# A change to a kernel

A Trainium2 kernel in raw Bass. Each change is traced through the code before it is run; then its result is given, and at the end why.

## The inputs

From the reference program:

~~~python
kernel_name = 'mk_adj_preln_d2_adj_r2_764b65'
~~~

The reference program's inputs, by name, type and shape:

~~~text
x: float32 [16, 512, 256]
adj: float32 [16, 512, 512]
L0_gnn_W1: float32 [512, 256]
L0_gnn_b1: float32 [512]
L0_gnn_gamma: float32 [512]
L0_gnn_beta: float32 [512]
L0_gnn_W2: float32 [256, 512]
L0_gnn_b2: float32 [256]
L1_gnn_Wv: float32 [256, 256]
L1_gnn_bv: float32 [256]
L1_gnn_aw: float32 [512, 1]
L1_gnn_ab: float32 [1]
L1_gnn_Wk: float32 [3, 256, 256]
L1_gnn_bk: float32 [3, 256]
~~~

## The kernel

This version passes the check below. Parts that the changes do not touch are left out, as marked.

~~~python
from contextlib import ExitStack
import math
import concourse.bass as bass
from concourse import mybir
P = 128
F32 = mybir.dt.float32
F32R = mybir.dt.float32r
I32 = mybir.dt.int32
ALU = mybir.AluOpType
ACT = mybir.ActivationFunctionType
FIRST_WAIT = 13
EPS_LN = 1e-5
EPS_ROW = 1e-12
SLOPE = 0.2
MID = (1.0 + SLOPE) / 2
ARM = (1.0 - SLOPE) / 2
class Step:
    def __init__(self, k4, par, k=None, batches=None):
        self.k4 = k4
        self.par = par
        self.k = k
        have = (lambda d: True) if k is None else (lambda d: 0 <= k + d < batches)
        self.here, self.prev, self.prev2, self.next, self.next2 = (have(d) for d in (0, -1, -2, 1, 2))
def at(s, ahead, tile=3):
    return s.k4 + (4 * ahead + tile + 1)
# ... lines 26 to 29 left out
def wait(eng, sem, value):
    if not isinstance(value, int) or value > 0:
        eng.wait_ge(sem, value)
def run_steps(eng, batches, body, setup=None):
    last = batches - 2
# ... lines 35 to 45 left out
def build(nc, x, adj, adj_t, w1_t, b1, gamma, beta, w2_t, b2, wv_t, bv, aw, ab, wk, bk, out):
    NB, C, D = x.shape
    HID = w1_t.shape[1]
    TI = C // P
    TD = D // P
    TH = HID // P
    assert (TI, TD, TH) == (4, 2, 4) and NB % 2 == 0
    D2 = D + 2
    WX = D2 + 2 * D
    with ExitStack() as ctx:
        def sb(name, shape, dt):
            return ctx.enter_context(nc.sbuf_tensor(name, [P] + shape, dt))
        def sem(name):
            return ctx.enter_context(nc.semaphore(name))
        ps0 = ctx.enter_context(nc.psum_tensor("ps0", [P, 4, 512], F32))
        ps1 = ctx.enter_context(nc.psum_tensor("ps1", [P, 4, 512], F32))
# ... lines 62 to 64 left out
        inc = sb("inc", [2, TI, C], F32R)
        inct = sb("inct", [2, TI, C], F32R)
        w_row = sb("w_row", [C], F32)
        h_f = sb("h_f", [TI, D], F32)
        h_hi = sb("h_hi", [TI, D2], F32R)
        h_lo = sb("h_lo", [TI, D], F32R)
        skip = sb("skip", [2, TI, D], F32)
# ... lines 72 to 75 left out
        xl = sb("xl", [TI, D], F32)
        g_f = xl
        xt_hi = sb("xt_hi", [TI * D], F32R)
        xt_lo = sb("xt_lo", [TI * D], F32R)
# ... lines 80 to 90 left out
        st_x = sb("st_x", [8, 6], F32)
        mv_x = sb("mv_x", [8, 2], F32)
        v_x = sb("v_x", [8], F32)
        minus_half = sb("minus_half", [8], F32)
        rs_x = sb("rs_x", [8], F32)
        nb_x = sb("nb_x", [8], F32)
# ... lines 97 to 101 left out
        landed_0 = sb("landed_0", [1], F32)
        landed_1 = sb("landed_1", [1], F32)
        be_cnt = sb("be_cnt", [TI], F32)
        be = sb("be", [2, TI], F32)
# ... lines 106 to 116 left out
        w2_hi = sb("w2_hi", [TH, D], F32R)
        w2_lo = sb("w2_lo", [TH, D], F32R)
        wk_hi = sb("wk_hi", [TD, WX], F32R)
        wk_lo = sb("wk_lo", [TD, WX], F32R)
        ident = sb("ident", [P], F32)
        b1_row = sb("b1_row", [HID], F32)
        b2_row = sb("b2_row", [D], F32)
        bk_row = sb("bk_row", [D], F32)
        c0_row = sb("c0_row", [D], F32)
        gam_c = sb("gam_c", [TH], F32)
        bet_c = sb("bet_c", [TH], F32)
        aw_c = sb("aw_c", [TD, 2], F32)
        bv_c = sb("bv_c", [TD], F32)
        ab_c = sb("ab_c", [1], F32)
        c_e = sb("c_e", [1], F32)
        w1_f = e_sb[:, 0:TD, :]
        w2_f = e_sb[:, TD:, :].rearrange("p a (b n) -> p (a b) n", n=D)
        w2_c = e_sb[:, 0:TD, :].rearrange("p a (b n) -> p (a b) n", n=D)
        wk_f = y10[:, :, :].rearrange("p (a b) n -> p a (b n)", a=TD)[:, :, 0:WX]
        wv_f = x1[:, 1, 0:TD, :]
        adj_late = r_sb[:, 0:2, :]
        bk_f = x1[:, 0, 0:3, :]
        beta_f = g_f[:, :, 0:P]
        bv_f = g_f[:, 0:TD, P:2 * P]
# ... lines 141 to 143 left out
        ld_w1, ld_w2, ld_w, su_gam = sem("ld_w1"), sem("ld_w2"), sem("ld_w"), sem("su_gam")
        ld_x, ld_a, ld_at, ld_wr, st_out = (sem(n) for n in ("ld_x", "ld_a", "ld_at", "ld_wr", "st_out"))
        ld_x0 = [sem(f"ld_x0_{h}") for h in range(2)]
        su_gb = sem("su_gb")
        ld_a0 = [sem(f"ld_a0_{c}") for c in range(TI)]
# ... lines 149 to 155 stand in the diff
            sem(n) for n in ("pe_m", "pe_u", "pe_z", "pe_nt", "pe_y", "pe_g", "pe_o"))
        pe_xt, pe_y2, pe_si, pe_y10, pe_p, pe_v = (
            sem(n) for n in ("pe_xt", "pe_y2", "pe_si", "pe_y10", "pe_p", "pe_v"))
        ac_hf, ac_m, ac_u, ac_relu, ac_nt, ac_y, ac_g = (
            sem(n) for n in ("ac_hf", "ac_m", "ac_u", "ac_relu", "ac_nt", "ac_y", "ac_g"))
        ac_xl, ac_v, ac_xt, ac_y2, ac_abs, ac_er, ac_exp, ac_a, ac_y10, ac_p = (
            sem(n) for n in ("ac_xl", "ac_v", "ac_xt", "ac_y2", "ac_abs", "ac_er", "ac_exp", "ac_a", "ac_y10", "ac_p"))
        po_xb, h_hi_made, h_lo_made, po_skip, po_out, po_y0, po_plo, po_glo = (
            sem(n) for n in ("po_xb", "h_hi_made", "h_lo_made", "po_skip", "po_out", "po_y0",
                             "po_plo", "po_glo"))
        dv_inc, dv_inct, dv_hw, dv_a, dv_alo = (sem(n) for n in ("dv_inc", "dv_inct", "dv_hw", "dv_a", "dv_alo"))
        dv_bec, dv_be, dv_mlo, dv_ulo, dv_dn, dv_z, dv_ntlo, dv_ylo, dv_g, dv_x1 = (
            sem(n) for n in ("dv_bec", "dv_be", "dv_mlo", "dv_ulo", "dv_dn", "dv_z", "dv_ntlo",
                             "dv_ylo", "dv_g", "dv_x1"))
        dv_stx, dv_st1, dv_mvx, po_rsx, dv_nbx, dv_str, dv_mvr, po_rsr, po_vx, po_vr, su_half = (
            sem(n) for n in ("dv_stx", "dv_st1", "dv_mvx", "po_rsx", "dv_nbx", "dv_str", "dv_mvr", "po_rsr",
                             "po_vx", "po_vr", "su_half"))
# ... lines 173 to 178 left out
        def f32(ap):
            return ap.bitcast(F32)
# ... lines 181 to 195 left out
        def _(sp):
# ... lines 197 to 233 left out
            def step(s):
# ... lines 235 to 261 left out
                if s.next2:
                    wait(sp, dv_inc, at(s, 1))
                    load_adj(s, 2, 0)
                    wait(sp, dv_hw, at(s, 1))
                    load_w_row(s, 2)
            run_steps(sp, NB, step)
            sp.wait_ge(st_out, 16 * (NB - 1 + TI))
        @block.gpsimd
        def _(pool):
            pool.memset(minus_half[:, :], -0.5).then_inc(su_half, 1)
            pool.memset(ln_eps[:, :], math.log(EPS_ROW)).then_inc(su_ones, 1)
            pool.memset(f32(h_hi[:, :, D:D2]), 1.0).then_inc(su_ones, 1)
            pool.memset(tables_in[:, :], 0.0).then_inc(su_ones, 1)
            pool.memset(inv_f, 1.0 / HID).then_inc(su_ones, 1)
            pool.memset(ones_f, 1.0).then_inc(su_pool, 1)
            pool.memset(ident[:, :], 0.0).then_inc(su_pool, 1)
            pool.wait_ge(su_pool, 2)
            pool.affine_select(out=ident[:, :], in_=ident[:, :], compare_op=ALU.not_equal, fill=1.0, base=0,
                               pattern=[[-1, P]], channel_multiplier=1).then_inc(su_pool, 1)
            pool.memset(f32(y2_hi[:, :, D:D2]), 1.0).then_inc(su_pool, 1)
            def rs_of_pair(s, lo_t):
                hi_t = lo_t + 2
                wait(pool, dv_mvx, at(s, 1, hi_t - 1))
                pool.tensor_scalar(v_x[:, lo_t:hi_t], mv_x[:, lo_t:hi_t, 1], EPS_LN, 1.0, ALU.add,
                                   ALU.mult).then_inc(po_vx, 2)
# ... lines 287 to 292 stand in the diff
                pool.tensor_scalar(v_x[:, lo_t:hi_t], mv_x[:, lo_t:hi_t, 1], EPS_LN, 1.0, ALU.add,
                                   ALU.mult).then_inc(po_vx, 4)
                wait(pool, po_vx, at(s, 1))
                pool.tensor_tensor(rs_x[:, lo_t:hi_t], v_x[:, lo_t:hi_t], minus_half[:, lo_t:hi_t],
                                   ALU.pow).then_inc(po_rsx, 4)
            def h_hi_of(s, t):
                pool.tensor_scalar(h_hi[:, t, 0:D], h_f[:, t, :], 1.0, 0.0, ALU.mult,
                                   ALU.add).then_inc(h_hi_made, 1)
            def h_lo_of(s, t):
                wait(pool, h_hi_made, at(s, 1, t))
                pool.tensor_tensor(h_lo[:, t, :], h_f[:, t, :], f32(h_hi[:, t, 0:D]),
                                   ALU.subtract).then_inc(h_lo_made, 1)
# ... lines 305 to 314 left out
            def h_parts(s):
                if s.next:
                    wait(pool, pe_m, at(s, 0))
# ... lines 318 to 321 left out
            def step(s):
                q, o = s.par, 1 - s.par
                if s.k == -1:
                    pool.wait_ge(su_half, 1)
                    rs_of_pair(s, 0)
                    rs_of_pair(s, 2)
                    for t in range(TI):
# ... lines 329 to 349 stand in the diff
                    for t in range(TI - 1):
                        wait(pool, ac_v, at(s, -2, t))
                        pool.tensor_tensor(x1[:, q, t, :], y10[:, t, D:], x1[:, q, t, :], ALU.add).then_inc(po_out, 1)
                if s.here:
                    wait(pool, dv_mvr, at(s, 0))
                    pool.tensor_scalar(v_r[:, :], mv_r[:, :, 1], EPS_LN, 1.0, ALU.add, ALU.mult).then_inc(po_vr, 4)
                    wait(pool, po_vr, at(s, 0))
                    pool.tensor_tensor(rs_r[:, :], v_r[:, :], minus_half[:, 0:TI], ALU.pow).then_inc(po_rsr, 4)
                if s.prev2 and s.prev:
                    for t in range(TI - 1, TI):
# ... lines 360 to 370 stand in the diff
                if s.here and s.next:
                    for t in range(TI):
                        wait(pool, ac_g, at(s, 0, t))
                        pool.tensor_tensor(g_lo[:, t, :], g_f[:, t, :], f32(g_hi[:, t, :]),
                                           ALU.subtract).then_inc(po_glo, 1)
                if s.k == 0:
# ... lines 377 to 384 stand in the diff
                if s.prev and not s.here:
                    y0_of(s, range(2))
                if s.prev:
                    for t in range(TI):
                        wait(pool, ac_p, at(s, -1, t))
                        pool.tensor_tensor(p_lo[:, t, :], y10[:, t, 0:D], f32(p_hi[:, t, :]),
                                           ALU.subtract).then_inc(po_plo, 1)
                if s.prev and not s.here:
                    y0_of(s, range(2, TI))
                if s.here and not s.next:
                    for h in range(2):
                        pair = slice(TI + 2 * h, TI + 2 * h + 2)
                        pool.wait_ge(dv_vx, h + 1)
                        pool.tensor_tensor(rs_x[:, pair], v_x[:, pair], minus_half[:, pair],
                                           ALU.pow).then_inc(po_rsx, 2)
            def setup():
                pool.wait_ge(dv_dn, TI)
                pool.wait_ge(ld_b2, 16)
# ... lines 403 to 418 stand in the diff
            run_steps(pool, NB, step, setup)
        @block.scalar
        def _(act):
            act.dma_start(gam_c[:, :], gamma).then_inc(ld_gb, 16)
            act.dma_start(bet_c[:, :], beta).then_inc(ld_gb, 16)
            act.dma_start(bv_c[:, :], bv).then_inc(ld_w, 16)
            act.dma_start(aw_c[:, :, :], aw).then_inc(ld_w, 16)
            act.dma_start(ab_c[:, :], rows(ab, 1)).then_inc(ld_w, 16)
# ... lines 427 to 436 left out
            def step(s):
# ... lines 438 to 442 left out
                def x_of(t):
                    if s.prev:
                        if not s.here:
                            wait(act, dv_nbx, at(s, 1, t))
                        elif t == 0:
                            wait(act, dv_nbx, at(s, 1, 1 if s.k == 1 else 3))
                        if t == 0:
                            wait(act, *glo(s, -1))
                        act.activation(xl[:, t, :], x1[:, o, t, :], ACT.Relu, bias=nb_x[:, TI + t:TI + t + 1],
                                       scale=rs_x[:, TI + t:TI + t + 1]).then_inc(ac_xl, 1)
                def relu(t):
                    if s.here:
                        wait(act, dv_z, at(s, 0, t))
                        act.activation(r_sb[:, t, :], r_sb[:, t, :], ACT.Relu).then_inc(ac_relu, 1)
# ... lines 457 to 463 stand in the diff
                            wait(act, dv_nbx, at(s, 1, t + 1))
                        elif t == 0:
                            wait(act, dv_nbx, at(s, 1))
                            wait(act, po_skip, at(s, 0))
                            wait(act, h_lo_made, at(s, 0))
                        act.activation(h_f[:, t, :], xin[:, t, :], ACT.Relu, bias=nb_x[:, t:t + 1],
                                       scale=rs_x[:, t:t + 1]).then_inc(ac_hf, 1)
# ... lines 471 to 474 left out
                def y2_of(t):
                    if s.prev:
                        wait(act, pe_y2, at(s, -1, t))
                        act.activation(y2_hi[:, t, 0:D], ps0[:, (t + 2) % 4, 0:D], ACT.Copy).then_inc(ac_y2, 1)
                def second_step_to_scores():
# ... lines 480 to 488 stand in the diff
                        y2_of(t)
                        h_of(t)
                def to_scores():
# ... lines 492 to 503 left out
                    else:
                        act.wait_ge(su_w2, 1)
                        act.activation(w2_hi[:, :, :], w2_c[:, :, :], ACT.Copy).then_inc(su_w2hi, 1)
                    relu(2)
                    xt_of(0)
# ... lines 509 to 521 stand in the diff
                    relu_v(1)
                    y2_of(0)
# ... lines 524 to 547 left out
                def eps_of_rows():
                    if s.prev:
                        for h in range(2):
                            act.activation(er[:, 2 * h:2 * h + 2], si[:, 2 - 2 * h:4 - 2 * h], ACT.Exp,
                                           bias=ln_eps[:, :], scale=-MID).then_inc(ac_er, 2)
# ... lines 553 to 623 left out
                nt_hi(3)
                hi_of_a(0)
# ... lines 626 to 636 stand in the diff
                    act.activation(wk_hi[:, :, :], wk_f, ACT.Copy).then_inc(su_wkhi, 1)
                    return
# ... lines 639 to 660 left out
        def _(pe):
            def mm(dst, stationary, moving, first, last):
                return pe.matmul(dst, stationary, moving, start=first, stop=last, skip_group_check=True)
            def col(t):
                return slice(t * P, (t + 1) * P)
            pe.wait_ge(su_pool, 3)
            for _ in range(FIRST_WAIT):
                mm(ps1[:, 3, 0:P], ident[:, :], ident[:, :], True, True)
            pe.wait_ge(su_ones, 3)
# ... lines 670 to 676 stand in the diff
                for c in range(TH):
                    last = mm(ps1[:, 3, 0:D], gam_f[:, c, :], w2_f[:, c, :], c == 0, c == TH - 1)
                last.then_inc(su_gam, 1)
            def products_of_weights():
# ... lines 681 to 689 stand in the diff
                q, o = s.par, 1 - s.par
                if s.here:
                    if s.k != 0:
                        wait(pe, dv_inct, at(s, 0))
                    for d in range(TD):
# ... lines 695 to 718 left out
                def v_last():
# ... lines 720 to 724 left out
                    for t in range(TI):
# ... lines 726 to 729 left out
                        for j in range(TI):
                            if t == 0:
                                wait(pe, po_plo, at(s, -2, j))
                            last = mm(ps1[:, t, 0:D], a_hi[:, j, col(t)], p_lo[:, j, :], False, j == TI - 1)
                        last.then_inc(pe_v, 1)
                def p_part(t, j):
# ... lines 736 to 741 stand in the diff
                    v_tile(s, 1, ps1)
                elif s.prev2 and s.prev:
# ... lines 744 to 746 left out
                    wait(pe, dv_x1, at(s, -1, 1))
                    v_tile(s, 2, ps1)
                elif s.prev2:
                    v_last()
                if s.here:
# ... lines 752 to 757 stand in the diff
                            if t == 0 and d == 0 and s.prev2:
                                wait(pe, dv_p, at(s, -2))
                            if s.k == 0 and t == 0:
                                pe.wait_ge(su_w1lo, d + 1)
                            u_hi, u_lo = part_a[:, d, col(t)], part_a[:, TD + d, col(t)]
                            mm(ps0[:, t, :], u_hi, w1_hi[:, d, :], d == 0, False)
                            mm(ps0[:, t, :], u_hi, w1_lo[:, d, :], False, False)
                            last = mm(ps0[:, t, :], u_lo, w1_hi[:, d, :], False, d == TD - 1)
# ... lines 766 to 773 stand in the diff
                        if s.here:
                            wait(pe, dv_z, at(s, 0, t))
                        else:
                            wait(pe, dv_v, at(s, -2, t))
                            wait(pe, ac_xl, at(s, -1, 2 * t + 1))
                        for j in range(2):
                            for d in range(TD):
                                last = pe.transpose(ps0[:, t, col(2 * j + d)], xl[:, 2 * t + j, col(d)],
                                                    ident[:, :])
                        last.then_inc(pe_xt, 2)
                if s.here:
                    v_tile(s, 2, ps1)
                    v_tile(s, 3, ps1)
                elif s.prev2 and s.prev:
                    wait(pe, dv_x1, at(s, -1, 2))
                    v_tile(s, 3, ps1)
                if s.prev:
                    if s.k == 1:
# ... lines 792 to 798 stand in the diff
                            xt = slice((2 * t + d) * P, (2 * t + d + 1) * P)
                            mm(ps0[:, bank, 0:D2], xt_hi[:, xt], wk_hi[:, d, 0:D2], d == 0, False)
                            mm(ps0[:, bank, 0:D2], xt_hi[:, xt], wk_lo[:, d, 0:D2], False, False)
                            last = mm(ps0[:, bank, 0:D2], xt_lo[:, xt], wk_hi[:, d, 0:D2], False, d == TD - 1)
                        last.then_inc(pe_y2, 1)
                def y10_tile(t, parts=range(TD)):
# ... lines 805 to 836 left out
                if s.here:
# ... lines 838 to 840 left out
                    for t in range(TI):
                        wait(pe, ac_relu, at(s, 0, t))
                        for c in range(TH):
                            last = pe.transpose(ps0[:, t, col(c)], r_sb[:, t, col(c)], ident[:, :])
                        last.then_inc(pe_nt, 1)
                y10_tile(2)
                y10_tile(3)
# ... lines 848 to 854 stand in the diff
                            wait(pe, ac_y10, at(s, -1, t))
                        bank = (t + 1) % 4
                        for c in range(TH):
                            mm(ps1[:, bank, 0:D], part_a[:, t, col(c)], w2_hi[:, c, :], c == 0, False)
                            mm(ps1[:, bank, 0:D], part_a[:, t, col(c)], w2_lo[:, c, :], False, False)
                            last = mm(ps1[:, bank, 0:D], part_b[:, t, col(c)], w2_hi[:, c, :], False, c == TH - 1)
                        last.then_inc(pe_y, 1)
# ... lines 862 to 880 stand in the diff
                def g_stage():
                    for t in range(TI):
                        for i in range(TI):
                            if t == 0:
                                wait(pe, dv_ylo, at(s, 0, i))
                            mm(ps1[:, (t + 1) % 4, 0:D], inc[:, q, i, col(t)], part_a[:, i, 0:D], i == 0, False)
                            last = mm(ps1[:, (t + 1) % 4, 0:D], inc[:, q, i, col(t)], part_a[:, i, D:], False,
                                      i == TI - 1)
                        last.then_inc(pe_g, 1)
                def g_last():
                    def part(t, i):
# ... lines 892 to 939 left out
                            last = p_part(t, j)
                        last.then_inc(pe_p, 1)
# ... lines 942 to 948 stand in the diff
                    g_stage()
                    p_stage()
# ... lines 951 to 966 left out
        def _(dve):
            def step(s):
                q, o = s.par, 1 - s.par
                def stats_x(t, ahead):
                    if s.next2 if ahead == 2 else s.next:
                        if s.k == -1:
                            dve.wait_ge(ld_x0[t // 2], 16)
                        elif t == 0:
                            wait(dve, ld_x, dma_at(s, ahead - 1))
                        dve.bn_stats(st_x[:, t, :], xin[:, t, :]).then_inc(dv_stx, 1)
# ... lines 977 to 986 left out
                def incidence(t):
                    if s.next:
                        if s.k == -1:
                            dve.wait_ge(ld_a0[t], 16)
                        elif t % 2 == 0:
                            wait(dve, ld_a, half_at(s, 0, t // 2))
                        if t == 0:
                            wait(dve, pe_g, at(s, -1))
                        dve.tensor_scalar(inc[:, o, t], adj_of(t), 0.0, None,
                                          ALU.not_equal).then_inc(dv_inc, 1)
                def u_lo(d, s=s):
                    if s.here:
                        wait(dve, ac_u, at(s, 0, 2 * d + 1))
                        dve.tensor_tensor(part_a[:, TD + d, :], ps0[:, d, :], f32(part_a[:, d, :]),
                                          ALU.subtract).then_inc(dv_ulo, 2)
# ... lines 1002 to 1004 left out
                def v_out(s, t, ps):
                    if s.prev2:
# ... lines 1007 to 1011 left out
                        dve.scalar_tensor_tensor(y10[:, t, D:], ps[:, t, 0:D], ri[:, s.par, t:t + 1], y10[:, t, D:],
                                                 ALU.mult, ALU.add).then_inc(dv_v, 1)
                        if not s.prev:
                            dve.wait_ge(dv_v, at(s, -2, t))
                            dve.scalar_tensor_tensor(x1[:, q, t, :], y10[:, t, D:], 0.0, x1[:, q, t, :],
                                                     ALU.max, ALU.add).then_inc(dv_out, 1)
# ... lines 1018 to 1024 stand in the diff
                    dve.memset(landed_0[:, :], 0.0)
                    for t in range(lo_t, hi_t):
                        last = dve.bn_aggr(mv_x[:, t, :], st_x[:, t, :])
                    last.then_inc(dv_mvx, hi_t - lo_t)
                def shift_of_x(lo_t, hi_t):
                    wait(dve, po_rsx, at(s, 1, hi_t - 1))
                    dve.scalar_tensor_tensor(nb_x[:, lo_t:hi_t], mv_x[:, lo_t:hi_t, 0], -1.0, rs_x[:, lo_t:hi_t],
                                             ALU.mult, ALU.mult).then_inc(dv_nbx, hi_t - lo_t)
                def norm_x():
                    lo_t, hi_t = (0 if s.next else TI), (2 * TI if s.prev else TI)
                    if s.next:
                        dve.wait_ge(dv_stx, at(s, 1))
# ... lines 1037 to 1060 left out
                def safe_total(s=s):
                    dve.wait_ge(dv_dnt[0], at(s, 0))
                    dve.scalar_tensor_tensor(safe, total, 0.0, neg, ALU.max, ALU.add).then_inc(dv_dnt[1], 4)
                def inverse_total(s=s):
                    dve.wait_ge(dv_dnt[1], at(s, 0))
                    dve.reciprocal(inv, safe).then_inc(dv_dnt[2], 4)
# ... lines 1067 to 1069 left out
                def z_tile(t):
                    if s.here:
                        if t == 0:
                            wait(dve, pe_nt, at(s, -1))
                            dve.wait_ge(dv_dn, at(s, 0))
                        wait(dve, pe_z, at(s, 0, t))
                        dve.scalar_tensor_tensor(r_sb[:, t, :], ps0[:, t, :], dn[:, t:t + 1], b1_row[:, :],
                                                 ALU.mult, ALU.add).then_inc(dv_z, 1)
                def stats_r(t):
                    if s.here:
                        wait(dve, ac_relu, at(s, 0, t))
                        dve.bn_stats(st_r[:, t, :], r_sb[:, t, :]).then_inc(dv_str, 1)
# ... lines 1082 to 1086 left out
                def lo_of_nt(t):
                    if s.here:
                        wait(dve, ac_nt, at(s, 0, t))
                        dve.tensor_tensor(part_b[:, t, :], ps0[:, t, :], f32(part_a[:, t, :]),
                                          ALU.subtract).then_inc(dv_ntlo, 1)
# ... lines 1092 to 1121 left out
                def m_parts():
                    be_tile(0)
                    be_tile(1)
                    m_lo(0)
                    be_tile(2)
                    m_lo(1)
                    be_tile(3)
                    m_lo(2)
                    m_lo(3)
# ... lines 1131 to 1152 left out
                def g_tile(t):
                    wait(dve, pe_g, at(s, 0, t))
                    dve.scalar_tensor_tensor(g_f[:, t, :], ps1[:, (t + 1) % 4, 0:D], be[:, q, t:t + 1],
                                             c0_row[:, :], ALU.mult, ALU.add).then_inc(dv_g, 1)
# ... lines 1157 to 1160 left out
                def inct_of():
                    wait(dve, ld_at, dma_at(s, 0))
                    wait(dve, pe_o, at(s, -1))
                    dve.tensor_scalar(inct[:, o], adjt_sb[:, o], 0.0, None, ALU.not_equal).then_inc(dv_inct, 4)
                def var_of_x1(h):
                    pair = slice(TI + 2 * h, TI + 2 * h + 2)
# ... lines 1167 to 1173 left out
                def x1_tile(t):
                    if t == 0:
                        wait(dve, st_out, dma_at(s, -2))
                        wait(dve, po_skip, at(s, 0))
                    wait(dve, pe_o, at(s, 0, t))
                    dve.scalar_tensor_tensor(x1[:, q, t, :], ps1[:, (t + 1) % 4, 0:D], dn[:, t:t + 1],
                                             skip[:, q, t, :], ALU.mult, ALU.add).then_inc(dv_x1, 1)
                def stats_x1(t):
                    dve.wait_ge(dv_x1, at(s, 0, t))
                    dve.bn_stats(st_x[:, TI + t, :], x1[:, q, t, :]).then_inc(dv_st1, 1)
# ... lines 1184 to 1193 left out
                def h_lo_of(t):
                    wait(dve, ac_hf, at(s, 1, t))
                    wait(dve, h_hi_made, at(s, 1, t))
                    dve.tensor_tensor(h_lo[:, t, :], h_f[:, t, :], f32(h_hi[:, t, 0:D]),
                                      ALU.subtract).then_inc(h_lo_made, 1)
                def first_loads():
                    def inct_tile(t):
                        dve.wait_ge(ld_at0[t], 16)
                        dve.tensor_scalar(inct[:, o, t, :], adjt_sb[:, o, t, :], 0.0, None,
                                          ALU.not_equal).then_inc(dv_inct, 1)
# ... lines 1204 to 1210 left out
                    incidence(0)
                    shift_of_x(2, 4)
                    h_lo_of(0)
                    incidence(1)
                    h_lo_of(1)
                    incidence(2)
                    h_lo_of(2)
# ... lines 1218 to 1234 stand in the diff
                def w1_lo_of(d):
                    dve.wait_ge(su_w1hi, d + 1)
                    dve.tensor_tensor(w1_lo[:, d, :], w1_f[:, d, :], f32(w1_hi[:, d, :]),
                                      ALU.subtract).then_inc(su_w1lo, 1)
                def first_step():
                    opening = Step(-4, 1, -1, NB)
# ... lines 1241 to 1251 left out
                    z_tile(0)
                    z_tile(1)
                    dve.wait_ge(su_gam, 1)
                    dve.wait_ge(su_w1lo, TD)
                    for c in range(TH):
                        last = dve.scalar_tensor_tensor(w2_c[:, c, :], w2_f[:, c, :], gam_c[:, c:c + 1],
# ... lines 1258 to 1320 stand in the diff
                if s.k == 0:
                    first_step()
                    return
                chain = iter(())
                if s.here or s.next:
                    chain = norm_x()
                elif s.prev:
                    for h in range(2):
                        pair = slice(TI + 2 * h, TI + 2 * h + 2)
                        dve.wait_ge(po_rsx, at(s, 1, 2 * h + 1))
                        dve.scalar_tensor_tensor(nb_x[:, pair], mv_x[:, pair, 0], -1.0, rs_x[:, pair], ALU.mult,
                                                 ALU.mult).then_inc(dv_nbx, 2)
                        v_out(s, h, ps0)
                    v_tile(2)
                def opening_of_steps():
# ... lines 1336 to 1357 left out
                        pass
                    v_tile(0)
                    z_tile(0)
# ... lines 1361 to 1384 stand in the diff
                    lo_of_y2(1)
                    incidence(1)
                    lo_of_y2(2)
                    stats_r(3)
                    lo_of_y2(3)
                def shift_of_part(part, made):
                    wait(dve, po_rsx, at(s, 1, made))
                    dve.scalar_tensor_tensor(nb_x[:, part], mv_x[:, part, 0], -1.0, rs_x[:, part],
                                             ALU.mult, ALU.mult).then_inc(dv_nbx, 2)
# ... lines 1394 to 1533 left out
~~~

## The check

Each version is built for the chip and then run in the instruction-level simulator with its race detector on. The run must end, and the outputs must be finite and agree with the reference within bounds. A version can fail by a data race, a semaphore race, a deadlock, NaN or inf, wrong values, a read of memory that it has not written, or a refusal by the build. The simulator fills memory that was never written with NaN and refuses most reads of bytes that still belong to an earlier tile.

## Change 1, to the kernel above

~~~diff
--- before.py
+++ after.py
@@ -149,7 +149,7 @@
         ld_at0 = [sem(f"ld_at0_{c}") for c in range(TI)]
         ld_b2, ld_gb = sem("ld_b2"), sem("ld_gb")
         su_ones, su_pool, su_rows, su_pe, su_c = (sem(n) for n in ("su_ones", "su_pool", "su_rows", "su_pe", "su_c"))
-        su_w2, su_wk = sem("su_w2"), sem("su_wk")
+        su_w2, su_wk, su_bet, su_c0 = sem("su_w2"), sem("su_wk"), sem("su_bet"), sem("su_c0")
         su_w1hi, su_w2hi, su_wkhi = (sem(n) for n in ("su_w1hi", "su_w2hi", "su_wkhi"))
         su_w1lo, su_w2lo, su_wklo = (sem(n) for n in ("su_w1lo", "su_w2lo", "su_wklo"))
         pe_m, pe_u, pe_z, pe_nt, pe_y, pe_g, pe_o = (
@@ -287,6 +287,14 @@
                 wait(pool, po_vx, at(s, 1, hi_t - 1))
                 pool.tensor_tensor(rs_x[:, lo_t:hi_t], v_x[:, lo_t:hi_t], minus_half[:, lo_t:hi_t],
                                    ALU.pow).then_inc(po_rsx, 2)
+            def rs_of_part(s, lo_t, made):
+                part = slice(lo_t, lo_t + TI)
+                wait(pool, dv_mvx, at(s, 1, made))
+                pool.tensor_scalar(v_x[:, part], mv_x[:, part, 1], EPS_LN, 1.0, ALU.add,
+                                   ALU.mult).then_inc(po_vx, 2)
+                wait(pool, po_vx, at(s, 1, made))
+                pool.tensor_tensor(rs_x[:, part], v_x[:, part], minus_half[:, part],
+                                   ALU.pow).then_inc(po_rsx, 2)
             def rs_of_x(s):
                 lo_t, hi_t = (0 if s.next else TI), (2 * TI if s.prev else TI)
                 wait(pool, dv_mvx, at(s, 1))
@@ -329,21 +337,21 @@
                         pool.wait_ge(ac_hf, t + 1)
                         h_hi_of(s, t)
                 elif s.k == 1:
-                    for lo_t, made in ((TI, 1), (0, 3)):
-                        part = slice(lo_t, lo_t + TI)
-                        wait(pool, dv_mvx, at(s, 1, made))
-                        pool.tensor_scalar(v_x[:, part], mv_x[:, part, 1], EPS_LN, 1.0, ALU.add,
-                                           ALU.mult).then_inc(po_vx, 2)
-                        wait(pool, po_vx, at(s, 1, made))
-                        pool.tensor_tensor(rs_x[:, part], v_x[:, part], minus_half[:, part],
-                                           ALU.pow).then_inc(po_rsx, 2)
+                    rs_of_part(s, 0, 3)
                 elif s.k != 0 and (s.next or s.here):
                     rs_of_x(s)
-                if s.next and s.k != -1:
+                def skip_of_first(c):
+                    pool.wait_ge(po_xb, c + 1)
+                    pool.wait_ge(ac_hf, c + 1)
+                    pool.tensor_tensor(skip[:, 0, c, :], skip[:, 0, c, :], h_f[:, c, :],
+                                       ALU.add).then_inc(po_skip, 1)
+                def xb_of_next():
                     wait(pool, ld_x, dma_at(s, 0))
                     wait(pool, dv_x1, at(s, -1))
                     for c in range(TI):
                         pool.tensor_tensor(skip[:, o, c, :], xin[:, c, :], b2_row[:, :], ALU.add).then_inc(po_xb, 1)
+                if s.next and s.k not in (-1, 0):
+                    xb_of_next()
                 if s.k not in (-1, 0):
                     h_parts(s)
                 if s.prev2 and s.prev:
@@ -360,11 +368,16 @@
                         wait(pool, ac_v, at(s, -2, t))
                         pool.tensor_tensor(x1[:, q, t, :], y10[:, t, D:], x1[:, q, t, :], ALU.add).then_inc(po_out, 1)
                 if s.k == 0:
+                    for c in range(2):
+                        skip_of_first(c)
                     rs_of_x(s)
                     wait(pool, pe_m, at(s, 0))
                     for t in range(TI):
                         pool.wait_ge(ac_hf, TI + t + 1)
                         h_hi_of(s, t)
+                    for c in range(2, TI):
+                        skip_of_first(c)
+                    xb_of_next()
                 if s.prev and s.here:
                     wait(pool, dv_alo, at(s, -1))
                     y0_of(s)
@@ -377,8 +390,9 @@
                     pool.wait_ge(dv_inct, 2 * TI)
                     for t in range(TI):
                         skip_of(s, t)
+                    rs_of_part(Step(4, 1, 1, NB), TI, 1)
                     pool.wait_ge(su_wkhi, 1)
-                    wait(pool, dv_x1, at(s, 0))
+                    wait(pool, dv_hw, at(s, 1))
                     for d in range(TD):
                         pool.tensor_tensor(wk_lo[:, d, :], wk_f[:, d, :], f32(wk_hi[:, d, :]),
                                            ALU.subtract).then_inc(su_wklo, 1)
@@ -403,16 +417,14 @@
                 for c in range(TI):
                     pool.wait_ge(ld_x0[c // 2], 16)
                     pool.tensor_tensor(skip[:, 0, c, :], xin[:, c, :], b2_row[:, :], ALU.add).then_inc(po_xb, 1)
-                for c in range(TI):
-                    pool.wait_ge(po_xb, c + 1)
-                    pool.wait_ge(ac_hf, c + 1)
-                    pool.tensor_tensor(skip[:, 0, c, :], skip[:, 0, c, :], h_f[:, c, :],
-                                       ALU.add).then_inc(po_skip, 1)
                 pool.wait_ge(ld_w, 16 * n_w)
                 for c in range(TD):
                     last = pool.tensor_scalar(bv_f[:, c, :], ones_f, bv_c[:, c:c + 1], 0.0, ALU.mult, ALU.add)
                 last.then_inc(su_rows, 1)
                 pool.tensor_tensor(bk_row[:, :], bk_f[:, 0, :], bk_f[:, 1, :], ALU.add).then_inc(su_rows, 1)
+                pool.wait_ge(su_w2hi, 1)
+                pool.tensor_tensor(w2_lo[:, :, :], w2_c[:, :, :], f32(w2_hi[:, :, :]),
+                                   ALU.subtract).then_inc(su_w2lo, 1)
                 pool.wait_ge(su_rows, 2)
                 pool.tensor_tensor(bk_row[:, :], bk_row[:, :], bk_f[:, 2, :], ALU.add).then_inc(su_rows, 1)
                 pool.wait_ge(su_rows, 3)
@@ -457,7 +469,7 @@
                 def xt_of(t):
                     if s.prev:
                         wait(act, pe_xt, at(s, -1, 2 * t + 1))
-                        act.activation(xt_hi[:, t * 512:(t + 1) * 512], ps0[:, t, :], ACT.Copy).then_inc(ac_xt, 2)
+                        act.activation(xt_hi[:, t * 512:(t + 1) * 512], (ps1 if s.k == 1 else ps0)[:, t, :], ACT.Copy).then_inc(ac_xt, 2)
                 def h_of(t):
                     if s.next:
                         if s.k == -1 and t % 2 == 0:
@@ -480,9 +492,9 @@
                     for t in range(TI):
                         x_of(t)
                     relu(0)
-                    relu(1)
                     xt_of(0)
                     xt_of(1)
+                    relu(1)
                     relu(2)
                     relu(3)
                     for t in range(TI):
@@ -509,13 +521,8 @@
                     relu(3)
                     xt_of(1)
                     if s.k == 0:
-                        act.wait_ge(su_pe, 1)
-                        act.activation(c_e[:, :], ps1[:, 2, 0:1], ACT.Identity, bias=ab_c[:, :]).then_inc(su_c, 1)
-                        act.activation(c0_row[:, :], ps1[:, 0, 0:D], ACT.Copy).then_inc(su_c, 1)
-                        act.activation(wk_f[:, :, D:D2], ps1[:, 1, 0:2 * TD].rearrange("p (a b) -> p a b", a=TD),
-                                       ACT.Copy).then_inc(su_wk, 1)
-                        act.wait_ge(su_c, 1)
-                        act.activation(c_e[:, :], ps1[:, 2, 1:2], ACT.Identity, bias=c_e[:, :]).then_inc(su_c, 1)
+                        act.wait_ge(su_bet, 1)
+                        act.activation(c0_row[:, :], ps1[:, 0, 0:D], ACT.Copy).then_inc(su_c0, 1)
                     if s.k != 0:
                         h_of(3)
                     relu_v(0)
@@ -626,11 +633,17 @@
                 exp(3)
                 y10_out(3)
                 if s.k == 0:
+                    act.wait_ge(su_w2lo, 1)
                     for t in range(TI):
                         y_hi(t)
-                    act.wait_ge(su_w2lo, 1)
                     for t in range(TI):
                         h_of(t)
+                    act.wait_ge(su_pe, 1)
+                    act.activation(c_e[:, :], ps0[:, 2, 0:1], ACT.Identity, bias=ab_c[:, :]).then_inc(su_c, 1)
+                    act.activation(wk_f[:, :, D:D2], ps0[:, 1, 0:2 * TD].rearrange("p (a b) -> p a b", a=TD),
+                                   ACT.Copy).then_inc(su_wk, 1)
+                    act.wait_ge(su_c, 1)
+                    act.activation(c_e[:, :], ps0[:, 2, 1:2], ACT.Identity, bias=c_e[:, :]).then_inc(su_c, 1)
                     g_hi_of()
                     m_hi()
                     act.wait_ge(su_wk, 1)
@@ -670,7 +683,8 @@
             def mean_of_beta():
                 pe.wait_ge(su_gb, 2)
                 for c in range(TH):
-                    mm(ps1[:, 0, 0:D], beta_f[:, c, :], w2_f[:, c, :], c == 0, c == TH - 1)
+                    last = mm(ps1[:, 0, 0:D], beta_f[:, c, :], w2_f[:, c, :], c == 0, c == TH - 1)
+                last.then_inc(su_bet, 1)
             def mean_of_gamma():
                 pe.wait_ge(su_gb, 1)
                 pe.wait_ge(ld_w2, 16)
@@ -681,9 +695,9 @@
                 pe.wait_ge(su_rows, 1)
                 for d in range(TD):
                     for c in range(TD):
-                        mm(ps1[:, 1, 2 * d:2 * d + 2], wv_f[:, c, col(d)], aw_c[:, c, :], c == 0, c == TD - 1)
+                        mm(ps0[:, 1, 2 * d:2 * d + 2], wv_f[:, c, col(d)], aw_c[:, c, :], c == 0, c == TD - 1)
                 for c in range(TD):
-                    last = mm(ps1[:, 2, 0:2], bv_f[:, c, :], aw_c[:, c, :], c == 0, c == TD - 1)
+                    last = mm(ps0[:, 2, 0:2], bv_f[:, c, :], aw_c[:, c, :], c == 0, c == TD - 1)
                 last.then_inc(su_pe, 1)
                 pe.wait_ge(su_pool, 4)
             def step(s):
@@ -736,6 +750,15 @@
                     mm(ps0[:, t, 0:D2], a_hi[:, j, col(t)], y2_hi[:, j, :], j == 0, False)
                     mm(ps0[:, t, 0:D], a_hi[:, j, col(t)], y2_lo[:, j, :], False, False)
                     return mm(ps0[:, t, 0:D2], a_lo[:, j, col(t)], y2_hi[:, j, :], False, j == TI - 1)
+                def second_transposes():
+                    for t in range(2):
+                        wait(pe, ac_xl, at(s, -1, 2 * t + 1))
+                        wait(pe, dv_x1, at(s, -1))
+                        for j in range(2):
+                            for d in range(TD):
+                                last = pe.transpose(ps1[:, t, col(2 * j + d)], xl[:, 2 * t + j, col(d)],
+                                                    ident[:, :])
+                        last.then_inc(pe_xt, 2)
                 if s.prev2 and s.here:
                     wait(pe, dv_x1, at(s, -1))
                     v_tile(s, 0, ps1)
@@ -752,6 +775,8 @@
                     for t in range(TI):
                         if s.k == 0 and t == 2:
                             mean_of_gamma()
+                        if s.k == 1 and t == 2:
+                            second_transposes()
                         for d in range(TD):
                             if t == 0:
                                 wait(pe, dv_ulo, at(s, 0, 2 * d + 1))
@@ -766,8 +791,7 @@
                         last.then_inc(pe_z, 1)
                 if s.k == 0:
                     mean_of_beta()
-                    products_of_weights()
-                if s.prev:
+                if s.prev and s.k != 1:
                     if s.here:
                         wait(pe, ac_xl, at(s, -1))
                     for t in range(2):
@@ -792,7 +816,7 @@
                         pe.wait_ge(su_wklo, TD)
                     for t in range(TI):
                         bank = (t + 2) % 4
-                        if s.here and t < 2:
+                        if s.here and (t < 2 or s.k == 1):
                             wait(pe, dv_z, at(s, 0, bank))
                         wait(pe, dv_xtlo, at(s, -1, t | 1))
                         for d in range(TD):
@@ -848,7 +872,7 @@
                 if s.here:
                     if s.k == 0:
                         pe.wait_ge(su_w2lo, 1)
-                        pe.wait_ge(su_c, 3)
+                        pe.wait_ge(su_c0, 1)
                     for t in range(TI):
                         wait(pe, dv_ntlo, at(s, 0, t))
                         if s.prev:
@@ -862,19 +886,26 @@
                 def m_first():
                     for i in range(TI):
                         pe.wait_ge(dv_inc, i + 1)
+                        pe.wait_ge(h_hi_made, i + 1)
+                        if i < TI - 1:
+                            for t in range(TI):
+                                mm(ps0[:, t, 0:D2], inc[:, o, i, col(t)], h_hi[:, i, :], i == 0, False)
+                        pe.wait_ge(h_lo_made, i + 1)
                         for t in range(TI):
-                            pe.wait_ge(h_hi_made, i + 1)
-                            mm(ps0[:, t, 0:D2], inc[:, o, i, col(t)], h_hi[:, i, :], i == 0, False)
-                        for t in range(TI):
-                            pe.wait_ge(h_lo_made, i + 1)
+                            if i == TI - 1:
+                                mm(ps0[:, t, 0:D2], inc[:, o, i, col(t)], h_hi[:, i, :], False, False)
                             last = mm(ps0[:, t, 0:D], inc[:, o, i, col(t)], h_lo[:, i, :], False, i == TI - 1)
                             if i == TI - 1:
                                 last.then_inc(pe_m, 1)
                 def m_stage():
-                    wait(pe, dv_inc, at(s, 1))
-                    wait(pe, h_lo_made, at(s, 1))
+                    if s.k != 0:
+                        wait(pe, dv_inc, at(s, 1))
+                        wait(pe, h_lo_made, at(s, 1))
                     for t in range(TI):
                         for i in range(TI):
+                            if s.k == 0 and t == 0:
+                                wait(pe, dv_inc, at(s, 1, i))
+                                wait(pe, h_lo_made, at(s, 1, i))
                             mm(ps0[:, t, 0:D2], inc[:, o, i, col(t)], h_hi[:, i, :], i == 0, False)
                             last = mm(ps0[:, t, 0:D], inc[:, o, i, col(t)], h_lo[:, i, :], False, i == TI - 1)
                         last.then_inc(pe_m, 1)
@@ -942,7 +973,11 @@
                 if s.k == -1:
                     m_first()
                 elif s.k == 0:
+                    pe.wait_ge(dv_ntlo, TI)
+                    products_of_weights()
                     g_stage()
+                    pe.wait_ge(su_c, 2)
+                    pe.wait_ge(su_wk, 1)
                     m_stage()
                 elif s.next:
                     m_stage()
@@ -1018,7 +1053,7 @@
                 def lo_of_xt(t):
                     if s.prev:
                         wait(dve, ac_xt, at(s, -1, 2 * t + 1))
-                        dve.tensor_tensor(xt_lo[:, t * 512:(t + 1) * 512], ps0[:, t, :],
+                        dve.tensor_tensor(xt_lo[:, t * 512:(t + 1) * 512], (ps1 if s.k == 1 else ps0)[:, t, :],
                                           f32(xt_hi[:, t * 512:(t + 1) * 512]), ALU.subtract).then_inc(dv_xtlo, 2)
                 def means_of_x(lo_t, hi_t):
                     wait(dve, dv_stx, at(s, 1, hi_t - 1))
@@ -1218,17 +1253,19 @@
                     h_lo_of(3)
                     incidence(3)
                     inct_tile(0)
-                    wait(dve, pe_m, at(s, 1))
-                    dve.tensor_scalar(be_cnt[:, :], ps0[:, :, D], 1.0, None, ALU.max).then_inc(dv_bec, 4)
-                    dve.wait_ge(dv_bec, at(s, 1))
-                    dve.reciprocal(be[:, o, :], be_cnt[:, :]).then_inc(dv_be, 4)
                     inct_tile(1)
+                    for h in range(2):
+                        pair = slice(2 * h, 2 * h + 2)
+                        wait(dve, pe_m, at(s, 1, 2 * h + 1))
+                        dve.tensor_scalar(be_cnt[:, pair], ps0[:, pair, D], 1.0, None, ALU.max).then_inc(dv_bec, 2)
+                        dve.wait_ge(dv_bec, at(s, 1, 2 * h + 1))
+                        dve.reciprocal(be[:, o, pair], be_cnt[:, pair]).then_inc(dv_be, 2)
+                    inct_tile(2)
                     m_lo(0)
                     m_lo(1)
-                    inct_tile(2)
                     m_lo(2)
+                    inct_tile(3)
                     m_lo(3)
-                    inct_tile(3)
                     dve.wait_ge(su_gb, 1)
                     sums(0)
                     sums(1)
@@ -1258,63 +1295,70 @@
                                                         ps1[:, 3, 0:D], ALU.mult, ALU.subtract)
                     last.then_inc(su_w2, 1)
                     z_tile(2)
+                    z_tile(3)
                     stats_r(0)
-                    z_tile(3)
                     stats_r(1)
-                    dve.wait_ge(su_w2hi, 1)
-                    dve.tensor_tensor(w2_lo[:, :, :], w2_c[:, :, :], f32(w2_hi[:, :, :]), ALU.subtract).then_inc(su_w2lo, 1)
-                    incidence(0)
-                    incidence(1)
+                    stats_r(2)
                     lo_of_nt(0)
-                    stats_r(2)
-                    lo_of_nt(1)
                     stats_r(3)
                     for _ in norm_r():
                         pass
+                    lo_of_nt(1)
                     lo_of_nt(2)
-                    for t in range(TI):
-                        stats_x(t, 1)
+                    stats_x(0, 1)
+                    stats_x(1, 1)
+                    lo_of_nt(3)
+                    stats_x(2, 1)
+                    stats_x(3, 1)
                     means_of_x(0, TI)
-                    lo_of_nt(3)
                     y_lo(0)
-                    incidence(2)
                     y_lo(1)
+                    incidence(0)
                     y_lo(2)
                     shift_of_x(0, TI)
+                    incidence(1)
                     y_lo(3)
+                    incidence(2)
+                    h_lo_of(0)
+                    dve.wait_ge(su_c0, 1)
+                    g_tile(0)
                     incidence(3)
-                    dve.wait_ge(su_c, 3)
-                    g_tile(0)
-                    h_lo_of(0)
+                    h_lo_of(1)
                     g_tile(1)
-                    h_lo_of(1)
-                    g_tile(2)
                     h_lo_of(2)
                     h_lo_of(3)
+                    g_tile(2)
                     g_tile(3)
+                    inct_of()
                     sums(0)
+                    m_parts()
                     sums(1)
-                    inct_of()
-                    m_parts()
+                    second = Step(4, 1, 1, NB)
+                    x1_tile(0)
+                    for t in range(1, TI):
+                        x1_tile(t)
+                        stats_x1(t - 1)
+                    stats_x1(TI - 1)
+                    for t in range(TI, 2 * TI):
+                        if t == TI:
+                            dve.wait_ge(dv_st1, at(s, 0))
+                            dve.memset(landed_0[:, :], 0.0)
+                        last = dve.bn_aggr(mv_x[:, t, :], st_x[:, t, :])
+                    last.then_inc(dv_mvx, 2)
                     sums(2)
+                    u_lo(0, second)
                     sums(3)
-                    second = Step(4, 1, 1, NB)
                     sign_of_total(second)
+                    wait(dve, po_rsx, at(second, 1, 1))
+                    dve.scalar_tensor_tensor(nb_x[:, TI:], mv_x[:, TI:, 0], -1.0, rs_x[:, TI:],
+                                             ALU.mult, ALU.mult).then_inc(dv_nbx, 2)
+                    u_lo(1, second)
+                    safe_total(second)
                     stats_x(0, 2)
-                    safe_total(second)
+                    inverse_total(second)
                     stats_x(1, 2)
-                    inverse_total(second)
-                    stats_x(2, 2)
-                    stats_x(3, 2)
-                    for t in range(TI):
-                        x1_tile(t)
                     wait(dve, dv_x1, at(s, 0))
                     dn_of_total(second)
-                    u_lo(0, second)
-                    stats_x1(0)
-                    u_lo(1, second)
-                    for t in range(1, TI):
-                        stats_x1(t)
                 if s.k == -1:
                     first_loads()
                     return
@@ -1361,24 +1405,22 @@
                     v_tile(1)
                     z_tile(1)
                 def second_step_to_y2():
-                    dve.wait_ge(dv_st1, at(s, -1))
+                    z_tile(0)
+                    stats_x(2, 1)
+                    stats_x(3, 1)
+                    dve.wait_ge(dv_stx, at(s, 1))
                     dve.memset(landed_0[:, :], 0.0)
-                    for t in range(TI, 2 * TI):
+                    for t in range(TI):
                         last = dve.bn_aggr(mv_x[:, t, :], st_x[:, t, :])
                     last.then_inc(dv_mvx, 2)
-                    for t in range(TI):
-                        last = dve.bn_aggr(mv_x[:, t, :], st_x[:, t, :])
-                    last.then_inc(dv_mvx, 2)
-                    z_tile(0)
-                    shift_of_part(slice(TI, 2 * TI), 1)
                     z_tile(1)
+                    lo_of_xt(0)
+                    z_tile(2)
+                    lo_of_xt(1)
+                    z_tile(3)
+                    shift_of_part(slice(0, TI), 3)
+                    incidence(0)
                     stats_r(0)
-                    z_tile(2)
-                    shift_of_part(slice(0, TI), 3)
-                    z_tile(3)
-                    lo_of_xt(0)
-                    lo_of_xt(1)
-                    incidence(0)
                     stats_r(1)
                     lo_of_y2(0)
                     stats_r(2)
~~~

### Trace

1. Hunks in order.
- Semaphores `su_bet` and `su_c0` are added.
- Pool gets a helper `rs_of_part` (`v_x`, `rs_x`, `po_vx`, `po_rsx`).
- Pool step: k=1 keeps only `rs_of_part(s, 0, 3)`. `skip_of_first` and `xb_of_next` are defined, and k=0 no longer runs the `xb` loop early.
- Pool k=0 block: `skip_of_first` 0 and 1, `rs_of_x`, wait `pe_m`, four `h_hi_of`, `skip_of_first` 2 and 3, `xb_of_next`.
- Pool late k=0: `rs_of_part(Step(4, 1, 1, NB), TI, 1)`; the wait before `wk_lo` becomes `dv_hw`.
- Pool setup loses the four `skip` additions and gains `w2_lo`.
- ACT: `xt_of` reads `ps1` at k=1; `relu(1)` moves; `c0_row` gets `su_bet`/`su_c0`; `c_e` and `wk_f` move after `h_of` and read `ps0` banks 1 and 2.
- PE: `su_bet`; products into `ps0`; `second_transposes` into `ps1`; waits in `y2`, `m_first`, `m_stage` and before `g_stage` change.
- DVE: `lo_of_xt` reads `ps1` at k=1; `be` goes in pairs; `first_step` and `second_step_to_y2` are reordered; `w2_lo` leaves DVE.

2. Counts of `dv_mvx` for the second step. `at(s, ahead, tile)` is `s.k4 + 4*ahead + tile + 1`, and `Step(-4, 1, -1, NB)` gives k4 = 4k. At k=-1 two increments of 2 make 4; at k=0 `means_of_x(0, TI)` makes 8; the new `inc(dv_mvx, 2)` for x1 makes 10. `rs_of_part(Step(4,1,1,NB), TI, 1)` waits `at` = 4+4+1+1 = 10. The k=1 call waits 4+4+3+1 = 12, met by the increment in `second_step_to_y2`. `po_vx` and `po_rsx` follow 8, 10, 12. These counts agree.

3. `w2_lo` on Pool: could it read `w2_c` before it exists? `pool.wait_ge(su_w2hi, 1)` follows ACT's copy, which follows `act.wait_ge(su_w2, 1)`, the DVE increment after all of `w2_c`. All three operands lie in SBUF, which Pool may access. ACT and PE wait `su_w2lo` before `y_hi` and the y products. That access is ordered.

4. Products now in `ps0` banks 1 and 2. Do readers of the transposed tile still hold those banks? The new `pe.wait_ge(dv_ntlo, TI)` comes after `lo_of_nt(3)`, itself after `ac_nt`, so both ACT's and DVE's reads are over. The next writer, `m_stage`, stands after `pe.wait_ge(su_c, 2)` and `pe.wait_ge(su_wk, 1)`, which close ACT's reads of banks 2 and 1. The banks are safe. For `c0_row` in `ps1` bank 0, `su_bet` orders the read and `su_c0` orders the later y products.

5. The moved `skip` additions. Before, setup did all four `skip_of_first`-like additions, giving `po_skip` = 4 ahead of step 0. What else depends on that count? ACT's `h_of` at t=0 has:
`wait(act, dv_nbx, at(s, 1))`, `wait(act, po_skip, at(s, 0))`, `wait(act, h_lo_made, at(s, 0))`.
At k=0, `s.next` holds and `s.k == -1` is false, so the `elif t == 0` arm runs. The values are `dv_nbx` ≥ 8, `po_skip` ≥ 0+0+3+1 = 4, `h_lo_made` ≥ 4. The wait protects `h_f`, which the skip additions read.

6. Pool at k=0 in the new order, with real values. `po_skip` is 0 on entry, since setup no longer touches it and step -1 only runs `rs_of_pair` and `h_hi_of`.
- `skip_of_first(0)`: `po_xb` ≥ 1, `ac_hf` ≥ 1; `po_skip` = 1.
- `skip_of_first(1)`: `po_skip` = 2.
- `rs_of_x(s)`: `dv_mvx` ≥ 8, then `po_rsx` = 8; DVE's `shift_of_x(0, TI)` makes `dv_nbx` 8.
- `wait(pool, pe_m, at(s, 0))`: 4, met by `m_first`.
- t=0: `pool.wait_ge(ac_hf, TI + t + 1)`, that is `ac_hf` ≥ 5.
Only after the four `h_hi_of` do `skip_of_first(2)` and `(3)` bring `po_skip` to 3 and 4.

7. Can `ac_hf` reach 5? Step -1 brings it to 4, one per tile. At k=0 the increments come from `for t in range(TI): h_of(t)`, with t=0 first, after `y_hi`; the other printed call is guarded by `if s.k != 0:`. `h_of(0)` is held at `po_skip` ≥ 4 while the count is 2. The remaining two increments stand on Pool's own stream behind `ac_hf` ≥ 5. Each side waits for the other.

8. Is there another source of `po_skip` in time? `skip_of(s, t)` at k=0 stands in the later `if s.k == 0:` block, behind `pool.wait_ge(dv_inct, 2 * TI)` and behind the blocked wait on the same stream. `h_parts` runs only for `s.k not in (-1, 0)`. Setup, printed whole here, increments `po_xb`, `su_rows` and `su_w2lo` alone ahead of that point. DVE's printed `first_step` has no `po_skip` increment; its `x1_tile(0)` also waits for 4. Nothing closes the cycle's gap. The Trainium skill's debugging page counts an unsatisfiable set of semaphore waits among the usual causes of a kernel hang.

9. Do the engines get as far as this on every schedule? Up to `h_of(0)`, ACT needs `su_w2lo` (Pool setup, before step 0) and `ac_y` work, all fed without Pool's step 0. Pool reaches `ac_hf` ≥ 5 once DVE publishes `dv_mvx` = 8. If some engine stopped sooner, the run would still not end. DVE then stalls at `h_lo_of(0)`, waiting `ac_hf` 5, and PE at `su_c` ≥ 2, since ACT's `c_e` now follows `h_of`.

10. Remaining places, briefly. `second_transposes` writes `ps1` banks 0 and 1 after `dv_x1` at(s,-1), which for k=1 is 4, so the x1 reads are done. `m_first` starts each bank at i == 0 and adds the held-back i = 3 product with `False`; the sums are whole. The `be` pairs wait `pe_m` 2 and then 4. Parts of the `dv_hw` producer are left out, so that moved wait is not judged.

11. Weighing: the printed lines give a cycle that does not depend on timing. Pool waits `ac_hf` ≥ 5, ACT waits `po_skip` ≥ 4, and the missing increments sit behind Pool's wait. No printed access before that point appears unordered. The forecast is a deadlock in step 0.

Verdict before the run: it deadlocks (chance of passing: 3 in 100).

### Result

The version deadlocked.

~~~text
DeadlockException: Deadlock detected!
simulate(): machine quiescent with 9 timeline(s) still parked — deadlock:
  Core 0: ACT waits for PL, PL waits for ACT.
  The program has branches, so an instruction said to be still to come may never run.
  Core 0: ACT is stuck at I-788 (EventSemaphore, just before kernel.py:481): po_skip (Sem170) is 2 and must be >= 4. PL I-282 (TensorTensor, kernel.py:346) would add 1, but comes 5 instructions after I-273, where PL is stuck; 21 more instructions would add to it.
  Core 0: PL is stuck at I-273 (TensorScalarPtr, kernel.py:307): ac_hf (Sem150) is 4 and must be >= 5. ACT I-789 (Activation, kernel.py:481) would add 1, but comes 1 instruction after I-788, where ACT is stuck; 19 more instructions would add to it.
  Core 0: SP is stuck at I-86 (EventSemaphore, just before kernel.py:231): ac_hf (Sem150) is 4 and must be >= 8. ACT I-789 (Activation, kernel.py:481) would add 1, but comes 1 instruction after I-788, where ACT is stuck; 19 more instructions would add to it.
  Core 0: PE is stuck at I-1772 (EventSemaphore, just before kernel.py:676): su_c (Sem126) is 0 and must be >= 2. ACT I-794 (Activation, kernel.py:642) would add 1, but comes 5 instructions after I-788, where ACT is stuck; 1 more instruction would add to it.
  Core 0: DVE is stuck at I-4327 (EventSemaphore, just before kernel.py:1232): ac_hf (Sem150) is 4 and must be >
~~~

## Trying a fix

Steps 6 and 7 found this cycle. ACT's I-788 holds `h_of(0)` with `po_skip` at 2 instead of 4; Pool's I-273, in `h_hi_of`, needs `ac_hf` at 5 and has 4. All four first-step `skip` additions must precede `pool.wait_ge(ac_hf, TI + t + 1)`; moving the last two keeps ACT's guard on `h_f`.

~~~diff
--- before.py
+++ after.py
@@ -372,10 +372,10 @@
                         skip_of_first(c)
                     rs_of_x(s)
+                    for c in range(2, TI):
+                        skip_of_first(c)
                     wait(pool, pe_m, at(s, 0))
                     for t in range(TI):
                         pool.wait_ge(ac_hf, TI + t + 1)
                         h_hi_of(s, t)
-                    for c in range(2, TI):
-                        skip_of_first(c)
                     xb_of_next()
                 if s.prev and s.here:
~~~

`skip_of_first(2)` and `(3)` need only `po_xb` and `ac_hf` at 3 and 4, both reached before step 0, so `po_skip` reaches 4 without `h_of(0)`. ACT then raises `ac_hf` to 5 and the cycle is gone. Totals stay the same, and `h_f` is still read before it is overwritten. The risk is a second fault further on, in the reordered work of the second step or behind left-out lines; the printed counts there agree. Chance of passing: 84 in 100.

The patched version passed the check.

The pass confirms that the cycle is gone and that no second fault hid behind it in the check; the patched version was not run on a chip. The patch cures the fault and gives up only the place of the last two additions behind the four `h_hi_of`. The forecast's "both reached before step 0" rests, for `po_xb`, on the left-out body of `run_steps`, which places `setup`. No other printed place needs mending.

## Why change 1 failed

The deciding rule comes from the code: a wait can pass only if the increments that its count needs do not stand behind a wait that itself depends on it. Before the change all four additions stood in Pool's `setup`, ahead of every step-0 wait for `ac_hf`, so the full count never depended on `h_of(0)`. A chip would hang too: the Trainium skill's page on debugging hangs lists unsatisfiable semaphore waits as a usual cause. Not run there.

The trace in hindsight. The forecast was right. Steps 6 and 7 decided it, and the message bears out their counts.

Step 7 is false in "the other printed call is guarded by `if s.k != 0:`". Besides the step-0 loop, two `h_of` calls are printed: the guarded `h_of(3)` and the `h_of(t)` in `second_step_to_scores`. The cycle is unaffected.

Step 9's "Pool setup, before step 0" rests on the left-out body of `run_steps`. Its "all fed without Pool's step 0" is not shown either: Pool's step 0 raises `po_rsr` in its `if s.here:` block, and the lines that wait for it are left out. Its doubt whether the engines reach the cycle is settled: ACT and PL are parked exactly there, and PE waits for `su_c` ≥ 2. Step 10 left the `dv_hw` wait unjudged; the patch does not alter it, and the patched version passed.

To carry over. When additions that release a buffer are split and part of them moves later on an engine's stream, check that none that the release count needs lands behind a wait whose increment comes from the instruction held by that count, or from work that depends on that instruction. Compare both counts with numbers for that step.
